# A change to a kernel

A Trainium2 kernel in raw Bass. Each change is traced through the code before it is run; then its result is given, and at the end why.

## The inputs

From the reference program:

~~~python
kernel_name = 'mk_adj_ffn_d2_adj_r2_12b235'
~~~

The reference program's inputs, by name, type and shape:

~~~text
x: float32 [2048, 128]
adj: int32 [2048, 2048]
L0_gnn_Wq: float32 [128, 128]
L0_gnn_bq: float32 [128]
L0_gnn_Wk: float32 [128, 128]
L0_gnn_bk: float32 [128]
L0_gnn_Wv: float32 [128, 128]
L0_gnn_bv: float32 [128]
L0_ffn_router_w: float32 [8, 128]
L0_ffn_w1: float32 [8, 128, 128]
L0_ffn_b1: float32 [8, 128]
L0_ffn_w2: float32 [8, 128, 128]
L0_ffn_b2: float32 [8, 128]
L1_gnn_W: float32 [128, 128]
L1_gnn_a: float32 [256, 1]
L1_ffn_Wg: float32 [128, 8]
L1_ffn_bg: float32 [8]
L1_ffn_bias: float32 [8]
L1_ffn_W1: float32 [8, 128, 256]
L1_ffn_b1: float32 [8, 256]
L1_ffn_W2: float32 [8, 256, 128]
L1_ffn_b2: float32 [8, 128]
~~~

## The kernel

This version passes the check below. Parts that the changes do not touch are left out, as marked.

~~~python
import concourse.bass as bass
from concourse import mybir
from contextlib import ExitStack
P = 128
N = 2048
D = 128
TILES = N // P
GROUP = 4
GROUPS = TILES // GROUP
PAIR = 2
GW = GROUP * P
CHUNKS = N // GW
EXPERTS = 8
# ... lines 14 to 18 left out
def two_layer_graph_moe(nc, a, out):
# ... lines 20 to 22 left out
    with ctx:
# ... lines 24 to 27 left out
        x = sb("x", [P, TILES, D])
# ... lines 29 to 37 left out
        mask_all = sb("mask_all", [P, TILES, N], bf16)
        z = sb("z", [P, 2, N])
        pT = sb("pT", [P, 2, TILES, PAIR * P])
        v = sb("v", [P, TILES, D])
# ... lines 42 to 74 left out
        neg_a = sb("neg_a", [P, TILES])
# ... lines 76 to 81 left out
        gates = sb("gates", [P, TILES, EXPERTS])
        gate_slot = sb("gate_slot", [P, GROUP, EXPERTS])
        gt = {n: sb(f"gt_{n}", [P, GROUP, EXPERTS])
              for n in ("logit", "w1", "first", "rest", "w2", "second")}
        gm = {n: sb(f"gm_{n}", [P, GROUP]) for n in ("max", "at1", "max2", "at2", "sum", "e2", "gate1", "gate2")}
        cT = sb("cT", [EXPERTS, GW])
        bank = [ctx.enter_context(nc.psum_tensor(f"bank{i}", [P, GW], f32)) for i in range(8)]
# ... lines 89 to 100 left out
        def need(eng, s, n):
            if isinstance(n, int) and n <= 0:
                return
            eng.wait_ge(s, n)
        def held(who, eng, *waits):
            for s, n in waits:
                need(eng, s, n)
            if any(not isinstance(n, int) for _, n in waits):
                eng.sem_inc(resumed[who], 1)
# ... lines 110 to 127 left out
        pre = NormChain("pre", 0)
        post = NormChain("post", GROUPS)
        att_neg = post.xn
        def norm_stats(dve, ch, i, g, *ready):
            held("dve", dve, (ch.aggregated, GROUP * i), *ready)
# ... lines 133 to 152 left out
        def norm_turn(pe, ch, i, b, *bank_free):
            held("pe", pe, (ch.centred, GROUP * i + GROUP), *bank_free)
            for u in range(GROUP):
                mm = pe.transpose(bank[b][:, u * P:(u + 1) * P], ch.xn[:, u, :], ident[:, :])
            mm.then_inc(ch.turned, 1)
# ... lines 158 to 164 left out
        first = {n: sb(f"first_{n}", shape) for n, shape in
                 (("stats", [P, TILES, 6]), ("mv", [P, TILES, 2]), ("var", [P, TILES]), ("rstd", [P, TILES]))}
        first_xn = (post.xn, pre.xn)
# ... lines 168 to 175 left out
        def first_stats_dve(dve, g):
            dve.wait_ge(x_loaded[g], 16)
            for n in tiles_in(g):
                dve.bn_stats(first["stats"][:, n, :], x[:, n, :]).then_inc(post.stats_done, 1)
            dve.wait_ge(post.stats_done, GROUP * (g + 1))
            for n in tiles_in(g):
                dve.bn_aggr(first["mv"][:, n, :], first["stats"][:, n, :]).then_inc(post.aggregated, 1)
        def first_rstd_gp(gp, g):
            mine = slice(GROUP * g, GROUP * (g + 1))
            gp.wait_ge(post.aggregated, GROUP * (g + 1))
            gp.tensor_scalar(first["var"][:, mine], first["mv"][:, mine, 1], EPS, None, ALU.add)\
              .then_inc(post.var_done, 1)
            gp.wait_ge(post.var_done, g + 1)
            gp.tensor_tensor(first["rstd"][:, mine], first["var"][:, mine], minus_half[:, :], ALU.pow)\
              .then_inc(post.rstd_done, 1)
        def first_centre_dve(dve, g):
# ... lines 192 to 194 left out
            for n in tiles_in(g):
                dve.tensor_scalar(first_xn[g % 2][:, n % GROUP, :], x[:, n, :], first["mv"][:, n, 0:1],
                                  first["rstd"][:, n:n + 1], ALU.subtract, ALU.mult).then_inc(post.centred, 1)
# ... lines 198 to 249 left out
        class Attention:
            def __init__(self, name):
                self.s = {k: sem(f"{name}_{k}") for k in ("mask_loaded0", "mask_loaded1", "mask_made", "mask_kept0", "mask_kept1", "adj_loaded0",
                          "adj_loaded1", "scores_ready",
                          "masked", "max_negated", "exp_done", "turned", "spilled0",
                          "spilled1", "inverted", "out_ready", "out_copied", "out_turned", "normed",
                          "neg_done", "neg_exp", "added", "x_done", "bent_ready", "summed")}
        at = [Attention("att0"), Attention("att1")]
        STEPS = TILES // 2
        QUARTERS = TILES // 4
# ... lines 260 to 293 left out
        def masked_max0(dve, A, g, u):
# ... lines 295 to 303 left out
            dve.tensor_reduce(neg_max[:, w:w + 1], mx4[:, w, :], AX.X, ALU.max, negate=True)\
# ... lines 305 to 338 left out
        def spill(eng, who, A, g, u, quarters=range(QUARTERS)):
            n, pair = GROUP * g + u, 2 * g + u // 2
            for q in quarters:
                if SPILLS[A is at[1]][q] != who:
# ... lines 343 to 351 left out
        def invert_dve(dve, A, g, u):
            n, pair = GROUP * g + u, 2 * g + u // 2
            held("dve", dve, (A.s["exp_done"], n + 1), (A.s["normed"], PAIR * (pair - 1)))
            dve.reciprocal(rinv[:, u:u + 1], rowsum[:, u:u + 1]).then_inc(A.s["inverted"], 1)
        def values_pe(pe, A, pair, w, part, parts):
            if part == 0:
                held("pe", pe, (A.s["spilled0"], 2 * PAIR * (pair + 1)), (A.s["spilled1"], 2 * PAIR * (pair + 1)))
            step = TILES // parts
            for j in range(part * step, part * step + step):
                mm = pe.matmul(bank[6 + w][:, 0:PAIR * P], v[:, j, :], pT[:, w, j, :],
                               start=j == 0, stop=j == TILES - 1)
# ... lines 363 to 376 left out
        def elu_start_dve(dve, A, pair, w):
            held("dve", dve, (A.s["out_turned"], pair + 1), (A.s["inverted"], PAIR * (pair + 1)))
            mine = slice(PAIR * w, PAIR * w + PAIR)
            for t in range(PAIR):
                dve.tensor_scalar(att[:, PAIR * w + t, :], bank[6 + w][:, t * P:(t + 1) * P],
                                  rinv[:, PAIR * w + t:PAIR * w + t + 1], None, ALU.mult)\
                   .then_inc(A.s["normed"], 1)
            held("dve", dve, (A.s["normed"], PAIR * (pair + 1)))
            dve.tensor_scalar(att_neg[:, mine, :], att[:, mine, :], 0.0, None, ALU.min).then_inc(A.s["neg_done"], 1)
            dve.scalar_tensor_tensor(pair_x(pair), att[:, mine, :], 0.0, pair_x(pair), ALU.max, ALU.add)\
               .then_inc(A.s["added"], 1)
# ... lines 388 to 391 left out
        def elu_end_dve(dve, A, pair, w):
            held("dve", dve, (A.s["neg_exp"], pair + 1), (A.s["added"], pair + 1))
# ... lines 394 to 397 left out
        ct_ready, ct_copied, b2_ready, b2_added = sem("ct_ready"), sem("ct_copied"), sem("b2_ready"), sem("b2_added")
        gates_kept, skip_added = sem("gates_kept"), sem("skip_added")
        GATE_STEPS = 18
        def gates_pe(pe, layer, i, g, b):
            held("pe", pe, (pre.lo_done, i + 1))
# ... lines 403 to 410 left out
        def gate_dve(dve, layer, i, g, b, k):
# ... lines 412 to 419 left out
                    ins = dve.tensor_scalar(T["logit"], lg, 1.0 / WSCALE, None, ALU.mult)
                else:
                    ins = dve.scalar_tensor_tensor(T["logit"], lg, 1.0 / WSCALE,
                                                   gbias[:, :].unsqueeze(1).broadcast_to([P, GROUP, EXPERTS]),
                                                   ALU.mult, ALU.add)
            elif k == 1:
                after(1)
                ins = dve.tensor_reduce(M["max"], T["logit"], AX.X, ALU.max)
            elif k == 2:
                after(2)
                ins = dve.tensor_tensor(T["logit"], T["logit"], wide(gm["max"]), ALU.subtract)
            elif k == 3:
                after(3)
                ins = dve.scalar_tensor_tensor(T["w1"], T["logit"], 0.0, orders, ALU.is_equal, ALU.mult)
            elif k == 4:
                after(4)
                ins = dve.tensor_reduce(M["at1"], T["w1"], AX.X, ALU.max)
            elif k == 5:
                after(5)
                ins = dve.tensor_tensor(T["first"], orders, wide(gm["at1"]), ALU.is_equal)
            elif k == 6:
                after(6)
                ins = dve.scalar_tensor_tensor(T["rest"], T["first"], -3.0e38, T["logit"], ALU.mult, ALU.add)
            elif k == 7:
                after(7, (gate_exp, i))
                ins = dve.tensor_reduce(M["max2"], T["rest"], AX.X, ALU.max)
            elif k == 8:
                after(8)
                ins = dve.tensor_tensor(T["w2"], T["rest"], wide(gm["max2"]), ALU.is_equal)
            elif k == 9:
                after(9)
                ins = dve.tensor_tensor(T["w2"], T["w2"], orders, ALU.mult)
            elif k == 10:
                after(0, (gate_exp, i + 1))
                ins = dve.tensor_scalar(M["sum"], M["e2"], 1.0, None, ALU.add)
            elif k == 11:
                after(10)
                ins = dve.tensor_reduce(M["at2"], T["w2"], AX.X, ALU.max)
            elif k == 12:
                after(11)
                ins = dve.reciprocal(M["gate1"], M["sum"])
            elif k == 13:
                after(12)
                ins = dve.tensor_tensor(T["second"], orders, wide(gm["at2"]), ALU.is_equal)
            elif k == 14:
                after(13)
                ins = dve.tensor_tensor(M["gate2"], M["e2"], M["gate1"], ALU.mult)
            elif k == 15:
                after(13)
                ins = dve.tensor_tensor(T["first"], T["first"], wide(gm["gate1"]), ALU.mult)
            elif k == 16:
                after(15)
                ins = dve.tensor_tensor(T["second"], T["second"], wide(gm["gate2"]), ALU.mult)
            elif k == 17:
                after(17, (ct_ready, i))
                ins = dve.tensor_tensor(gate_slot[:, :, :], T["first"], T["second"], ALU.add)
            else:
                after(17, (gates_kept, i))
                dve.tensor_tensor(gates[:, bass.ts(g, GROUP), :], T["first"], T["second"], ALU.add)\
                   .then_inc(gates_kept, 1)
                return
            ins.then_inc(gate_step, 1)
        def gates_act(act, i):
            held("act", act, (gate_step, GATE_STEPS * i + 8))
            act.activation(gm["e2"][:, :], gm["max2"][:, :], ACT.Exp).then_inc(gate_exp, 1)
        def bias2_turn_pe(pe, i, b):
            held("pe", pe, (gate_step, GATE_STEPS * (i + 1)))
            for u in range(GROUP):
                mm = pe.transpose(bank[b][0:EXPERTS, u * P:(u + 1) * P], gate_slot[:, u, :], ident[:, :])
            mm.then_inc(ct_ready, 1)
        def bias2_act(act, i, b):
            held("act", act, (ct_ready, i + 1), (b2_ready, i))
            act.activation(cT[:, :], bank[b][0:EXPERTS, :], ACT.Copy).then_inc(ct_copied, 1)
        def bias2_pe(pe, layer, i, b):
            held("pe", pe, (ct_copied, i + 1))
            for u in range(GROUP):
                mm = pe.matmul(bank[b][:, u * P:(u + 1) * P], cT[:, u * P:(u + 1) * P],
                               (b2a, b2b)[layer][:, :], start=True, stop=True)
            mm.then_inc(b2_ready, 1)
        def skip_gp(gp, i, g):
# ... lines 500 to 507 stand in the diff
        class Experts:
            def __init__(self, name, halves):
# ... lines 510 to 516 stand in the diff
                self.added = sem(f"{name}_added")
        ex = [Experts("exp0", 1), Experts("exp1", 2)]
        def expert_w1(layer, s, e, k):
            return w1a[:, s, e, :] if layer == 0 else w1b[s][:, (2 * e + k) * P:(2 * e + k + 1) * P]
        def expert_w2(layer, e, k):
            return w2a[:, e, :] if layer == 0 else w2b[:, (2 * e + k) * D:(2 * e + k + 1) * D]
        def hidden_pe(pe, layer, i, g, e):
            X = ex[layer]
            for k in range(X.halves):
# ... lines 526 to 532 stand in the diff
                mm.then_inc(X.hidden, 1)
        def fire_act(act, layer, g, e):
            X = ex[layer]
            for k in range(X.halves):
                m = X.m * g + X.halves * e + k
                r = (X.halves * e + k) % H_RING
                held("act", act, (X.hidden, m + 1),
                     (X.mixed_in, EXPERTS * g + e + 1 - H_RING // X.halves))
                b = (X.halves * e + k) % X.hidden_banks
# ... lines 542 to 552 stand in the diff
                    mm = pe.matmul(bank[b][:, u * P:(u + 1) * P], hid[r][:, u * P:(u + 1) * P],
                                   expert_w2(layer, e, k), start=k == 0, stop=k == X.halves - 1)
            mm.then_inc(X.mixed_in, 1)
        def add_dve(dve, layer, i, g, e, u):
            X = ex[layer]
# ... lines 558 to 566 stand in the diff
        b_ready, b_done, a_ready, a_done = sem("b_ready"), sem("b_done"), sem("a_ready"), sem("a_done")
        def wh_pe(pe, g):
            held("pe", pe, (post.lo_done, GROUPS + g + 1))
            for u in range(GROUP):
                for n, (s, t) in enumerate(SPLIT3):
                    mm = pe.matmul(bank[6][:, u * P:(u + 1) * P], xT[:, g, s, u * P:(u + 1) * P],
                                   wa[:, t, :], start=n == 0, stop=n == 2)
            mm.then_inc(wh_ready, 1)
        def wh_act(act, g):
            held("act", act, (wh_ready, g + 1))
            act.activation(v[:, bass.ts(g, GROUP), :], tiles_of(6), ACT.Copy, scale=1.0 / WSCALE)\
               .then_inc(wh_done, 1)
        def whT_pe(pe, g):
            held("pe", pe, (wh_done, g + 1))
            for n, (s, t) in enumerate(SPLIT3):
                mm = pe.matmul(bank[6][:, :], wa[:, s, :], xT[:, g, t, :], start=n == 0, stop=n == 2)
            mm.then_inc(whT_ready, 1)
        def whT_act(act, g):
            held("act", act, (whT_ready, g + 1))
            act.activation(whT[:, :], bank[6][:, :], ACT.Copy, scale=1.0 / WSCALE).then_inc(whT_done, 1)
        def b_pe(pe, g):
            held("pe", pe, (whT_done, g + 1))
            pe.matmul(bank[6][:, :], a2rep[:, :], whT[:, :], start=True, stop=True).then_inc(b_ready, 1)
        def b_act(act, g):
            held("act", act, (b_ready, g + 1))
            act.activation(bcast_b[:, bass.ts(g, GW)], bank[6][:, :], ACT.Copy).then_inc(b_done, 1)
        def a_pe(pe, g):
            held("pe", pe, (b_done, g + 1))
            for u in range(GROUP):
                mm = pe.matmul(bank[6][:, u:u + 1], whT[:, u * P:(u + 1) * P], acol[:, 0:1],
                               start=True, stop=True)
            mm.then_inc(a_ready, 1)
        def a_act(act, g):
            held("act", act, (a_ready, g + 1))
            act.activation(neg_a[:, bass.ts(g, GROUP)], bank[6][:, 0:GROUP], ACT.Copy, scale=-(1.0 - SLOPE))\
               .then_inc(a_done, 1)
        early_splits = [
            (w_raw, wq[:, 0, :, :], wq[:, 1, :, :]),
            (g_raw[:, 0, :], g0[:, 0, :], g0[:, 1, :]),
            (g_raw[:, 1, :], g1[:, 0, :], g1[:, 1, :]),
            (wa_raw, wa[:, 0, :], wa[:, 1, :]),
            (w1a_raw, w1a[:, 0, :, :], w1a[:, 1, :, :]),
        ]
        late_splits = [(w1b_raw, w1b[0], w1b[1])]
        N_EARLY = len(early_splits)
        def split_act(act, splits):
            for raw, hi, lo in splits:
                act.activation(hi, raw, ACT.Copy, scale=WSCALE).then_inc(split_hi, 1)
        def split_dve(dve, splits, base):
            for n, (raw, hi, lo) in enumerate(splits):
                dve.wait_ge(split_hi, base + n + 1)
                dve.scalar_tensor_tensor(lo, raw, WSCALE, hi, ALU.mult, ALU.subtract).then_inc(split_lo, 1)
        FIRST_BANK, PRE_BANK, POST_BANK = 3, 7, 6
        def before(g, u, pairs):
            pair, w = 2 * g + u // 2 - pairs, (u // 2 + pairs) % 2
            return pair, w, not (isinstance(pair, int) and pair < 0)
        def attention_pe(pe, layer):
            A = at[layer]
            i = GROUPS * layer
            def body(g, last):
                for u in range(GROUP):
                    if layer == 0 and not (last and u == GROUP - 1):
                        scores_pe(pe, A, g + (u + 1) // GROUP, (u + 1) % GROUP)
                    pair, w, there = before(g, u, 2)
                    if there and u % 2 == 0:
                        turn_back_pe(pe, A, pair, w)
                    pair, w, there = before(g, u, 1)
                    for q in range(QUARTERS):
                        turn_pe(pe, A, g, u, q)
                        if there:
                            values_pe(pe, A, pair, w, QUARTERS * (u % 2) + q, PAIR * QUARTERS)
            if layer == 0:
                pe.wait_ge(q_lo, GROUPS)
                pe.wait_ge(k_lo, GROUPS)
                pe.wait_ge(v_done, GROUPS)
                scores_pe(pe, A, 0, 0)
            else:
                pe.wait_ge(wh_done, GROUPS)
            body(0, False)
            with pe.Fori(1, GROUPS - 1) as g:
                body(g, False)
            body(GROUPS - 1, True)
            norm_turn(pe, pre, i, FIRST_BANK, *[(A.s["masked"], CHUNKS * TILES)] * (layer == 0))
            pairs = TILES // PAIR
            values_pe(pe, A, pairs - 1, 1, 0, 4)
            turn_back_pe(pe, A, pairs - 2, 0)
            gates_pe(pe, layer, i, 0, FIRST_BANK)
# ... lines 654 to 656 left out
            bias2_turn_pe(pe, i, FIRST_BANK)
            turn_back_pe(pe, A, pairs - 1, 1)
            bias2_pe(pe, layer, i, FIRST_BANK)
        def attention_dve(dve, layer):
            A = at[layer]
            i = GROUPS * layer
            def body(g, last):
                for u in range(GROUP):
                    if layer == 1:
                        spill(dve, "dve", A, g, u, (0,))
                    if not (last and u == GROUP - 1):
                        (masked_max0, masked_max1)[layer](dve, A, g + (u + 1) // GROUP, (u + 1) % GROUP)
                    spill(dve, "dve", A, g, u, range(layer, QUARTERS))
                    pair, w, there = before(g, u, 2)
                    if there:
                        (elu_start_dve, elu_end_dve)[u % 2](dve, A, pair, w)
                    invert_dve(dve, A, g, u)
                    if layer == 1 and last and u == 1:
                        split_dve(dve, late_splits, N_EARLY)
                    if layer == 0 and not (last and u + 2 >= GROUP):
                        mask_dve(dve, A, g + (u + 2) // GROUP, (u + 2) % GROUP)
                    if last and u == 1:
                        norm_stats(dve, pre, i, 0, (A.s["x_done"], PAIR))
            (masked_max0, masked_max1)[layer](dve, A, 0, 0)
            if layer == 0:
                split_dve(dve, early_splits[1:], 1)
                dve.wait_ge(consts_made, 3 + EXPERTS)
                dve.wait_ge(rest_loaded, 128)
                dve.tensor_scalar(a2rep[:, :], ident[:, :], 0.0, acol[:, 1:2], ALU.mult, ALU.add)\
                   .then_inc(bias_made, 1)
                dve.tensor_tensor(gbias[:, :], gbias[:, :], gbias2[:, :], ALU.add).then_inc(bias_made, 1)
                dve.wait_ge(bias_made, 3)
            body(0, False)
            with dve.Fori(1, GROUPS - 1) as g:
                body(g, False)
            body(GROUPS - 1, True)
            norm_lo(dve, pre, i, 0, FIRST_BANK)
            pairs = TILES // PAIR
            elu_start_dve(dve, A, pairs - 2, 0)
            for k in range(GATE_STEPS + 1):
                gate_dve(dve, layer, i, 0, FIRST_BANK, k)
                if k == 9:
                    elu_end_dve(dve, A, pairs - 2, 0)
            elu_start_dve(dve, A, pairs - 1, 1)
            bias2_dve(dve, layer, i, 0, FIRST_BANK)
            elu_end_dve(dve, A, pairs - 1, 1)
        def attention_act(act, layer):
            A = at[layer]
            i = GROUPS * layer
            def bend(g, u, last):
                if layer == 1 and not (last and u + 2 >= GROUP):
                    bend_act(act, A, g + (u + 2) // GROUP, (u + 2) % GROUP)
            def body(g, last):
                for u in range(GROUP):
                    pair, w, there = before(g, u, 2)
                    if there and u % 2 == 0:
                        out_act(act, A, pair, w)
                    bend(g, u, last)
                    spill(act, "act", A, g, u)
                    if not (last and u == GROUP - 1):
                        exp_act(act, A, g + (u + 1) // GROUP, (u + 1) % GROUP)
                    if layer == 1 and last and u == 0:
                        act.wait_ge(late_w_loaded, 32)
                        split_act(act, late_splits)
                    if there and u % 2 == 0:
                        elu_act(act, A, pair, w)
            if layer == 1:
                act.wait_ge(a_done, GROUPS)
                act.wait_ge(b_done, GROUPS)
                bend_act(act, A, 0, 0)
                bend_act(act, A, 0, 1)
            exp_act(act, A, 0, 0)
            body(0, False)
            with act.Fori(1, GROUPS - 1) as g:
                body(g, False)
            body(GROUPS - 1, True)
            norm_hi(act, pre, i, 0, FIRST_BANK)
            pairs = TILES // PAIR
            out_act(act, A, pairs - 2, 0)
            elu_act(act, A, pairs - 2, 0)
            gates_act(act, i)
# ... lines 738 to 765 stand in the diff
            if step == 0:
                read_out = [(a_done, j)] if isinstance(j, int) else []
                norm_turn(pe, post, GROUPS + j, POST_BANK, (at[0].s["normed"], TILES), *read_out)
            if step == 1:
                wh_pe(pe, j)
            if step == 2:
                whT_pe(pe, j)
            if step == 3:
                b_pe(pe, j)
            if step == 4:
                a_pe(pe, j)
        def post_act(act, j, step):
            if step == 0:
                norm_hi(act, post, GROUPS + j, j, POST_BANK)
            if step == 1:
                wh_act(act, j)
            if step == 2:
                whT_act(act, j)
            if step == 3:
                b_act(act, j)
            if step == 4:
                a_act(act, j)
        def post_dve(dve, j, step):
            if step == -2:
                norm_stats(dve, post, GROUPS + j, j, (ex[0].added, GROUP * EXPERTS * (j + 1)))
            if step == 1:
                norm_lo(dve, post, GROUPS + j, j, POST_BANK)
        def experts_act(act, layer, g, first, last):
            i, j = GROUPS * layer + g, g - 1
            for e in range(EXPERTS + 1):
# ... lines 796 to 822 stand in the diff
                    for u in range(GROUP):
                        add_dve(dve, layer, i, g, e, u)
                        slot = GROUP * (e - GATES_AT) + u
                        if not last and slot >= 0:
                            for k in range((GATE_STEPS + 1) * slot // SLOTS, (GATE_STEPS + 1) * (slot + 1) // SLOTS):
                                gate_dve(dve, layer, i + 1, g + 1, PRE_BANK, k)
        def over_groups(eng, body):
            body(0, True, False)
            with eng.Fori(1, GROUPS - 1) as g:
                body(g, False, False)
            body(GROUPS - 1, False, True)
        block = ctx.enter_context(nc.Block())
        @block.sync
        def _(sp):
            for t in range(GROUPS):
                sp.dma_start(x[:, GROUP * t:GROUP * t + GROUP, :],
                             a["x"][GW * t:GW * (t + 1), :].rearrange("(u p) d -> p u d", p=P)).then_inc(x_loaded[t], 16)
            A = at[0]
            adj_load(sp, A, 0, 0)
            adj_load(sp, A, 0, 1)
            def stream(g, last):
                for u in range(GROUP):
                    mask_keep(sp, A, g, u)
                    if not (last and u + 2 >= GROUP):
                        adj_load(sp, A, g + (u + 2) // GROUP, (u + 2) % GROUP)
            stream(0, False)
            with sp.Fori(1, GROUPS - 1) as g:
                stream(g, False)
            stream(GROUPS - 1, True)
            for s in (A.s["mask_kept0"], A.s["mask_kept1"]):
                sp.wait_ge(s, 16 * STEPS)
            sp.wait_ge(A.s["masked"], CHUNKS * TILES)
            A = at[1]
            def replay(g):
                for u in range(GROUP):
                    mask_load(sp, A, g, u)
            replay(0)
            replay(1)
            for s in (A.s["mask_loaded0"], A.s["mask_loaded1"]):
                sp.wait_ge(s, 16 * LATE_TILES // 2)
            sp.dma_start(w1b_raw, a["w1b"][:, :]).then_inc(late_w_loaded, 16)
            sp.dma_start(w2b, a["w2b"][:, :]).then_inc(late_w_loaded, 16)
            with sp.Fori(2, GROUPS) as g:
                replay(g)
            stored = sem("stored")
            for g in range(GROUPS):
                sp.wait_ge(ex[1].added, GROUP * EXPERTS * (g + 1))
                sp.dma_start(out[GW * g:GW * (g + 1), :].rearrange("(u p) d -> p u d", p=P),
                             x[:, GROUP * g:GROUP * g + GROUP, :]).then_inc(stored, 16)
            sp.wait_ge(stored, 16 * GROUPS)
        @block.gpsimd
        def _(gp):
            gp.memset(minus_half[:, :], -0.5).then_inc(consts_made, 1)
            gp.memset(ident[:, :], 0.0).then_inc(consts_made, 1)
            for e in range(EXPERTS):
                gp.memset(order[:, :, e], float(EXPERTS - e)).then_inc(consts_made, 1)
            gp.wait_ge(consts_made, 2 + EXPERTS)
            gp.affine_select(out=ident[:, :], in_=ident[:, :], compare_op=ALU.not_equal, fill=1.0, base=0,
                             pattern=[[-1, P]], channel_multiplier=1).then_inc(consts_made, 1)
            for g in range(GROUPS):
                first_rstd_gp(gp, g)
            def pre_gp(layer, g):
                norm_rstd(gp, pre, GROUPS * layer + g)
                norm_centre_gp(gp, pre, GROUPS * layer + g, g)
                if layer == 0:
                    skip_gp(gp, g, g)
            def post_gp(j):
                norm_rstd(gp, post, GROUPS + j)
                norm_centre_gp(gp, post, GROUPS + j, j)
            pre_gp(0, 0)
            pre_gp(0, 1)
            with gp.Fori(1, GROUPS - 1) as g:
                pre_gp(0, g + 1)
                post_gp(g - 1)
            post_gp(GROUPS - 2)
            post_gp(GROUPS - 1)
            gp.wait_ge(b_done, GROUPS)
            A = at[1]
            for u in range(GROUP):
                sum_gp(gp, A, 0, u)
            with gp.Fori(1, GROUPS) as g:
                for u in range(GROUP):
                    sum_gp(gp, A, g, u)
            with gp.Fori(0, GROUPS) as g:
                pre_gp(1, g)
        @block.scalar
        def _(act):
            for dst, name in ((w_raw, "wqkv"), (bq[:, :], "bq"), (bk[:, :], "bk")):
                act.dma_start(dst, a[name]).then_inc(qkv_w_loaded, 16)
            act.dma_start(bvb[:, :], a["bv"].partition_broadcast(P)).then_inc(qkv_w_loaded, 16)
            for dst, name in ((g_raw[:, 0, :], "router"), (g_raw[:, 1, :], "wg"), (wa_raw, "wa"),
                              (w1a_raw, "w1a")):
                act.dma_start(dst, a[name]).then_inc(w1a_loaded, 16)
            for dst, name in ((w2a[:, :, :], "w2a"), (b1a[:, :], "b1a"), (b1b[:, :], "b1b"), (b2a[:, :], "b2a"),
                              (b2b[:, :], "b2b"), (acol[:, :], "acol")):
                act.dma_start(dst, a[name]).then_inc(rest_loaded, 16)
            for dst, name in ((gbias[:, :], "bg"), (gbias2[:, :], "gate_bias")):
                act.dma_start(dst, a[name].partition_broadcast(P)).then_inc(rest_loaded, 16)
            act.wait_ge(qkv_w_loaded, 64)
            split_act(act, early_splits[:1])
            first_hi_act(act, 0)
            first_hi_act(act, 1)
            for g in range(GROUPS):
                if g + 2 < GROUPS:
                    first_hi_act(act, g + 2)
                qkv_act(act, g)
# ... lines 929 to 940 stand in the diff
            pe.wait_ge(consts_made, 3 + EXPERTS)
            pe.wait_ge(split_lo, 1)
            first_turn_pe(pe, 0)
            first_turn_pe(pe, 1)
            for g in range(GROUPS):
                if g + 2 < GROUPS:
# ... lines 947 to 959 stand in the diff
            for g in range(GROUPS):
                first_stats_dve(dve, g)
            dve.wait_ge(qkv_w_loaded, 64)
            dve.tensor_scalar(bqs[:, :], bq[:, :], QSCALE, None, ALU.mult).then_inc(bias_made, 1)
            split_dve(dve, early_splits[:1], 0)
            first_centre_dve(dve, 0)
            first_centre_dve(dve, 1)
            first_lo_dve(dve, 0)
            first_centre_dve(dve, 2)
            for g in range(GROUPS):
                if g + 1 < GROUPS:
                    first_lo_dve(dve, g + 1)
                if g + 3 < GROUPS:
                    first_centre_dve(dve, g + 3)
                if g == 0:
                    mask_dve(dve, at[0], 0, 0)
                    mask_dve(dve, at[0], 0, 1)
                qkv_dve(dve, g)
            attention_dve(dve, 0)
            over_groups(dve, lambda *at_g: experts_dve(dve, 0, *at_g))
            for step in range(-2, 5):
                post_dve(dve, GROUPS - 1, step)
            attention_dve(dve, 1)
            over_groups(dve, lambda *at_g: experts_dve(dve, 1, *at_g))
def kernel(**inputs):
    import numpy as np
    import concourse.bacc as bacc
    from concourse import mybir
    from concourse.bass_utils import run_bass_kernel_spmd
    i = {k: np.asarray(v) for k, v in inputs.items()}
    E, Dm = i["L0_ffn_w1"].shape[0], i["x"].shape[1]
    halves = i["L1_ffn_W1"].shape[2] // Dm
    laid = {
        "x": i["x"],
        "adj": i["adj"],
        "wqkv": np.stack([i["L0_gnn_Wq"].T, i["L0_gnn_Wk"].T, i["L0_gnn_Wv"].T], axis=1),
        "bq": i["L0_gnn_bq"][:, None],
        "bk": i["L0_gnn_bk"][:, None],
        "bv": i["L0_gnn_bv"],
        "router": i["L0_ffn_router_w"].T,
        "w1a": i["L0_ffn_w1"].transpose(1, 0, 2),
        "b1a": i["L0_ffn_b1"].T,
        "w2a": i["L0_ffn_w2"].transpose(1, 0, 2),
        "b2a": i["L0_ffn_b2"],
        "wa": i["L1_gnn_W"],
        "acol": i["L1_gnn_a"].reshape(2, Dm).T,
        "wg": i["L1_ffn_Wg"],
        "bg": i["L1_ffn_bg"],
        "gate_bias": i["L1_ffn_bias"],
        "w1b": i["L1_ffn_W1"].transpose(1, 0, 2).reshape(Dm, E * halves * Dm),
        "b1b": i["L1_ffn_b1"].reshape(E, halves, Dm).transpose(2, 0, 1).reshape(Dm, E * halves),
        "w2b": i["L1_ffn_W2"].reshape(E, halves, Dm, Dm).transpose(2, 0, 1, 3).reshape(Dm, E * halves * Dm),
        "b2b": i["L1_ffn_b2"],
    }
    nc = bacc.Bacc("TRN2", target_bir_lowering=False, num_devices=1, dynamic_dma_scratch_size=4096)
    arrays, aps = {}, {}
    for name, array in laid.items():
        array = np.ascontiguousarray(array)
        arrays[f"in_{name}"] = array
        aps[name] = nc.dram_tensor(f"in_{name}", array.shape, mybir.dt.from_np(array.dtype), kind="ExternalInput").ap()
    out = nc.dram_tensor("out_0", i["x"].shape, mybir.dt.float32, kind="ExternalOutput").ap()
    two_layer_graph_moe(nc, aps, out)
    r = run_bass_kernel_spmd(nc, [arrays], core_ids=[0])
    return r.results[0]["out_0"]
~~~

## The check

Each version is built for the chip and then run in the instruction-level simulator with its race detector on. The run must end, and the outputs must be finite and agree with the reference within bounds. A version can fail by a data race, a semaphore race, a deadlock, NaN or inf, wrong values, a read of memory that it has not written, or a refusal by the build. The simulator fills memory that was never written with NaN and refuses most reads of bytes that still belong to an earlier tile.

## Change 1, to the kernel above

~~~diff
--- before.py
+++ after.py
@@ -500,8 +500,8 @@
             held("gp", gp, (pre.centred, GROUP * (i + 1)))
             gp.tensor_tensor(x[:, bass.ts(g, GROUP), :], x[:, bass.ts(g, GROUP), :], pre.xn[:, :, :], ALU.add)\
                .then_inc(skip_added, 1)
-        def bias2_dve(dve, layer, i, g, b):
-            held("dve", dve, (b2_ready, i + 1), (skip_added, g + 1 if layer == 0 else GROUPS))
+        def bias2_dve(dve, layer, i, g, b, *x_ready):
+            held("dve", dve, (b2_ready, i + 1), *x_ready, (skip_added, g + 1 if layer == 0 else GROUPS))
             dve.tensor_tensor(x[:, bass.ts(g, GROUP), :], x[:, bass.ts(g, GROUP), :], tiles_of(b), ALU.add)\
                .then_inc(b2_added, 1)
         hid = [pT[:, 0, 2 * r:2 * r + 2, :].rearrange("p t n -> p (t n)") for r in range(H_RING)]
@@ -510,7 +510,7 @@
                 self.halves = halves
                 self.m = EXPERTS * halves
                 self.hidden_banks = 2 * halves
-                self.output_banks = 6 - self.hidden_banks
+                self.output_banks = 4 - halves
                 self.hidden = sem(f"{name}_hidden")
                 self.fired = sem(f"{name}_fired")
                 self.mixed_in = sem(f"{name}_mixed_in")
@@ -526,7 +526,7 @@
                 m = X.m * g + X.halves * e + k
                 b = (X.halves * e + k) % X.hidden_banks
                 held("pe", pe, (pre.lo_done, i + 1), (X.fired, m + 1 - X.hidden_banks),
-                     *[(b2_added, i + 1)] * (isinstance(g, int) and g == 0))
+                     *[(b2_added, i + 1)] * (isinstance(g, int) and g == 0 and b == FIRST_BANK))
                 for n, (s, t) in enumerate(SPLIT3):
                     mm = pe.matmul(bank[b][:, :], expert_w1(layer, s, e, k), xT[:, g, t, :],
                                    start=n == 0, stop=n == 2)
@@ -542,11 +542,18 @@
                 act.activation(hid[r], bank[b][:, :], (ACT.Gelu, ACT.Relu)[layer],
                                bias=(b1a[:, e:e + 1], b1b[:, 2 * e + k:2 * e + k + 1])[layer],
                                scale=1.0 / WSCALE).then_inc(X.fired, 1)
+        def output_bank(X, e):
+            return X.hidden_banks + e % X.output_banks
+        def bank_before(X, e):
+            if e >= X.output_banks:
+                return e - X.output_banks
+            return max(o for o in range(EXPERTS) if output_bank(X, o) == output_bank(X, e)) - EXPERTS
         def mix_pe(pe, layer, g, e):
             X = ex[layer]
+            b = output_bank(X, e)
             held("pe", pe, (X.fired, X.m * g + X.halves * (e + 1)),
-                 (X.added, GROUP * (EXPERTS * g + e + 1 - X.output_banks)))
-            b = X.hidden_banks + e % X.output_banks
+                 (X.added, GROUP * (EXPERTS * g + bank_before(X, e) + 1)),
+                 *[(b2_added, GROUPS * layer + 1)] * (isinstance(g, int) and g == 0 and b == FIRST_BANK))
             for u in range(GROUP):
                 for k in range(X.halves):
                     r = (X.halves * e + k) % H_RING
@@ -558,9 +565,11 @@
             if u == 0:
                 ready = [(X.mixed_in, EXPERTS * g + e + 1), (X.added, GROUP * (EXPERTS * g + e))]
                 if e == 0:
-                    ready += [(b2_added, i + 1), (gates_kept, i + 1)]
+                    ready += [(gates_kept, i + 1), (b2_added, i), (skip_added, g + 1 if layer == 0 else GROUPS)]
+                if e == BIAS_AT + 2:
+                    ready += [(b2_added, i + 1)]
                 held("dve", dve, *ready)
-            b, n = X.hidden_banks + e % X.output_banks, GROUP * g + u
+            b, n = output_bank(X, e), GROUP * g + u
             dve.scalar_tensor_tensor(x[:, n, :], bank[b][:, u * P:(u + 1) * P],
                                      gates[:, n, e:e + 1], x[:, n, :], ALU.mult, ALU.add).then_inc(X.added, 1)
         wh_ready, wh_done, whT_ready, whT_done = sem("wh_ready"), sem("wh_done"), sem("whT_ready"), sem("whT_done")
@@ -738,28 +747,33 @@
             out_act(act, A, pairs - 1, 1)
             bias2_act(act, i, FIRST_BANK)
             elu_act(act, A, pairs - 1, 1)
-        GATES_AT = 4
+        GATES_AT = 5
         SLOTS = GROUP * (EXPERTS - GATES_AT)
+        BIAS_AT = 2
+        BIAS_BANK = (5, 6)
+        AHEAD = 2
         def experts_pe(pe, layer, g, first, last):
             i, j = GROUPS * layer + g, g - 1
             post_on = layer == 0 and not first
             def beside(e):
                 if not last:
                     if e == 3:
-                        norm_turn(pe, pre, i + 1, PRE_BANK, (b2_added, i + 1), (at[layer].s["normed"], TILES))
+                        norm_turn(pe, pre, i + 1, PRE_BANK, (at[layer].s["normed"], TILES))
                     if e == GATES_AT:
                         gates_pe(pe, layer, i + 1, g + 1, PRE_BANK)
-                    if e == EXPERTS:
-                        bias2_turn_pe(pe, i + 1, PRE_BANK)
-                        bias2_pe(pe, layer, i + 1, PRE_BANK)
+                if not first:
+                    if e == BIAS_AT:
+                        bias2_turn_pe(pe, i, BIAS_BANK[layer])
+                    if e == BIAS_AT + 1:
+                        bias2_pe(pe, layer, i, BIAS_BANK[layer])
                 if post_on:
                     post_pe(pe, j, e - 4)
             for e in range(EXPERTS):
                 beside(e)
-                if e + 1 < EXPERTS:
-                    hidden_pe(pe, layer, i, g, e + 1)
+                if e + AHEAD < EXPERTS:
+                    hidden_pe(pe, layer, i, g, e + AHEAD)
                 elif not last:
-                    hidden_pe(pe, layer, i + 1, g + 1, 0)
+                    hidden_pe(pe, layer, i + 1, g + 1, e + AHEAD - EXPERTS)
                 mix_pe(pe, layer, g, e)
             beside(EXPERTS)
         def post_pe(pe, j, step):
@@ -796,27 +810,27 @@
                 if not last:
                     if e == 3:
                         norm_hi(act, pre, i + 1, g + 1, PRE_BANK)
-                    if e == 6:
+                    if e == 7:
                         gates_act(act, i + 1)
-                    if e == EXPERTS:
-                        bias2_act(act, i + 1, PRE_BANK)
+                if not first and e == BIAS_AT:
+                    bias2_act(act, i, BIAS_BANK[layer])
                 if layer == 0 and not first:
                     post_act(act, j, e - 4)
                 if e < EXPERTS:
-                    if e + 1 < EXPERTS:
-                        fire_act(act, layer, g, e + 1)
+                    if e + AHEAD < EXPERTS:
+                        fire_act(act, layer, g, e + AHEAD)
                     elif not last:
-                        fire_act(act, layer, g + 1, 0)
+                        fire_act(act, layer, g + 1, e + AHEAD - EXPERTS)
         def experts_dve(dve, layer, g, first, last):
             i, j = GROUPS * layer + g, g - 1
             for e in range(EXPERTS + 1):
                 if not last:
                     if e == 0:
                         norm_stats(dve, pre, i + 1, g + 1, (at[layer].s["x_done"], PAIR * (g + 2)))
-                    if e == 3:
+                    if e == 4:
                         norm_lo(dve, pre, i + 1, g + 1, PRE_BANK)
-                    if e == EXPERTS:
-                        bias2_dve(dve, layer, i + 1, g + 1, PRE_BANK)
+                if not first and e == BIAS_AT + 2:
+                    bias2_dve(dve, layer, i, g, BIAS_BANK[layer], (ex[layer].added, GROUP * (EXPERTS * g + e)))
                 if layer == 0 and not first:
                     post_dve(dve, j, e - 4)
                 if e < EXPERTS:
@@ -929,12 +943,14 @@
             act.wait_ge(w1a_loaded, 64)
             split_act(act, early_splits[1:])
             attention_act(act, 0)
-            fire_act(act, 0, 0, 0)
+            for e in range(AHEAD):
+                fire_act(act, 0, 0, e)
             over_groups(act, lambda *at_g: experts_act(act, 0, *at_g))
             for step in range(5):
                 post_act(act, GROUPS - 1, step)
             attention_act(act, 1)
-            fire_act(act, 1, 0, 0)
+            for e in range(AHEAD):
+                fire_act(act, 1, 0, e)
             over_groups(act, lambda *at_g: experts_act(act, 1, *at_g))
         @block.tensor
         def _(pe):
@@ -947,13 +963,15 @@
                     first_turn_pe(pe, g + 2)
                 qkv_pe(pe, g)
             attention_pe(pe, 0)
-            hidden_pe(pe, 0, 0, 0, 0)
+            for e in range(AHEAD):
+                hidden_pe(pe, 0, 0, 0, e)
             over_groups(pe, lambda *at_g: experts_pe(pe, 0, *at_g))
             for step in range(5):
                 post_pe(pe, GROUPS - 1, step)
             attention_pe(pe, 1)
             pe.wait_ge(split_lo, N_EARLY + 1)
-            hidden_pe(pe, 1, GROUPS, 0, 0)
+            for e in range(AHEAD):
+                hidden_pe(pe, 1, GROUPS, 0, e)
             over_groups(pe, lambda *at_g: experts_pe(pe, 1, *at_g))
         @block.vector
         def _(dve):
~~~

### Trace

**1. The diff, hunk by hunk.**
- `bias2_dve` gains `*x_ready` waits.
- `output_banks` goes from `6 - hidden_banks` to `4 - halves`: 4 to 3 in layer 0 (banks 2, 3, 4), 2 unchanged in layer 1 (banks 4, 5).
- `hidden_pe` waits on `b2_added` only for bank 3.
- `output_bank` and `bank_before` are new, and `mix_pe` waits on `X.added` through them and on `b2_added` for bank 3.
- `add_dve` at e=0 waits `b2_added >= i` (was i+1) and `skip_added`; at e=4 it waits `b2_added >= i+1`.
- `GATES_AT` goes 4 to 5; `BIAS_AT=2`, `BIAS_BANK=(5, 6)` and `AHEAD=2` are new.
- The bias of group g moves from the end of group g-1 in bank 7 into group g: PE at e=2 and 3, ACT at e=2, DVE at e=4.
- `norm_turn` loses `(b2_added, i+1)`. `norm_lo` moves from e=3 to 4, `gates_act` from e=6 to 7.
- The prologues issue two hidden and two fire steps.

**2. Output bank rotation.** In layer 0, e=0..7 use banks 2,3,4,2,3,4,2,3. The next group's e=0 (bank 2) last met e=6, e=1 (bank 3) met e=7, and e=2 (bank 4) met e=5. `bank_before` gives -2, -1, -3. For g=1, e=0 the wait is `4*(8-2+1) = 28`, which is the seventh expert's adds; e=1 gives 32 and e=2 gives 24. For e>=3 it is e-3. Layer 1 gives -2 and -1, then e-2. Every reused bank waits for its exact reader.

**3. Are hidden writes safe without `b2_added` in group 0?** Layer 0 hidden banks are 0 and 1. PE has already waited `masked >= CHUNKS*TILES` in `norm_turn` for the score banks. `values_pe` waits all of `spilled0` and `spilled1` for the last pair, so spill reads have finished. `FIRST_BANK` is 3: layer 0 meets it in mix e=1, which waits `b2_added >= 1`; layer 1 meets it in hidden e=1, k=1, which waits `b2_added >= 5`. Those imply that the bias and gate readers of bank 3 are done.

**4. The hidden ring.** `hid` lies in `pT[:, 0]`. `fire_act` waits `X.hidden`, incremented by matmuls behind all `values_pe` on PE. The Trainium skill's TensorE page says matmuls start and complete in program order, so the last reads of `pT` precede the write.

**5. Bank 7 without the dropped wait.** Group g's `norm_turn(i+1)` at e=3 writes bank 7. Its last reader for g>=1 was gate step 0 of index i. PE passed `bias2_turn_pe(i)` at e=2, which waits `gate_step >= 18*(i+1)`, covering that read. For g=0 the previous reader was `elu_start_dve` on bank 6+w=7, and `normed >= 16` remains. Then `gates_pe` at e=5 waits `lo_done`.

**6. The new bias bank.** Layer 0 uses bank 5, outside 0-4, 6 and 7. Layer 1 uses bank 6; hidden and output take 0-5. The post work that uses bank 6 belongs to layer 0, and the attention read of bank 6 precedes the layer 1 gate steps on DVE. Does the next group's turn overwrite unread bias? Turn i+1 waits `gate_step` for i+1, and those steps run at DVE e>=5, after add e=4 waited `b2_added >= i+1`. `gate_slot` survives: step 17 for i+1 waits `ct_ready >= i+1`, which is the turn of i. `cT` is rewritten only after `b2_ready >= i`.

**7. x updates in groups 1 to 3.** `bias2_dve` at e=4 waits `added >= 4*(8g+4)`, so experts 0-3 have landed. Add e=4 waits `b2_added >= i+1`. Add e=0 now waits `skip_added >= g+1` in layer 0 and `>= GROUPS` in layer 1, replacing the order the earlier bias gave. Each of groups 1, 2, 3 gets one bias, the last one included because the test is `not first`. Post statistics and stores wait the full 32 adds of a group, hence the bias too.

**8. Group 0's first add: is the bias visible?** `bias2_dve` at the end of `attention_dve` writes x tiles 0-3. Add e=0 in group 0 waits `b2_added >= 0` in layer 0 and `>= 4` in layer 1, neither of which names that write. `gates_kept` was met earlier, and `mixed_in >= 1` does not depend on it either, since hidden 0 and mix 0 avoid bank 3. So no direct wait remains.

What lies between is `elu_end_dve`, then `norm_stats` of group 1. Its body is left out. `first_stats_dve` shows the pattern: `bn_stats ... .then_inc`, a DVE wait on `stats_done`, then `bn_aggr`. `bn_aggr` needs the new statistics, so such a wait on a later DVE instruction is expected. The Trainium skill's PSUM page says the VectorE queue is strict FIFO and that engine-attached updates fire at completion. A completed later `bn_stats` then places the bias before the add. The VectorE page also says that one intervening DVE op removed the stale read it measured. This closes on indirect order; the risk is that the detector might want the direct wait.

**9. Gate cycle.** There are 12 slots for 19 steps. Step 7 falls in slot 5 (e=6, u=1), step 10 in slot 6 (e=6, u=2). `gates_act` at ACT e=7 needs eight steps, and DVE reaches those before it blocks on `gate_exp`. ACT first needs fire(g+1, 0), hence PE hidden at e=6. That waits `lo_done` from DVE e=4 and, in layer 0, `fired >= 8g+7`, which is expert 6 at ACT e=4. If the ring also requires mix 6, that mix needs adds of expert 3 (layer 0) or 4 (layer 1), done before the block. Even a layer 1 ring demand for mix 7 needs only adds of expert 5. `H_RING` is left out, but neither case closes a cycle.

**10. Look-ahead and bias cycle.** Hidden e+2 waits fire(e) in layer 0 (`m+1-2`) and the halves of expert e in layer 1 (`m+1-4`), issued two ACT trips earlier. At PE e=2 the turn waits gate steps of the previous group, whose adds need only mixes already issued. ACT e=2 copies, PE e=3 multiplies after `norm_turn`, whose statistics came at DVE e=0, and DVE e=4 adds. On gpsimd, `pre_gp(0, g+1)` precedes `post_gp(g-1)`, matching DVE e=0 then e=2. At the last group nothing looks ahead past e=7.

**11. Forecast.** Banks, values and progress all close on printed waits. The riskiest access is group 0's add at e=0 reading x after `bias2_dve`, ordered by the intervening `norm_stats` chain on the same FIFO engine and not by `b2_added`. A race report there is possible but less likely than a pass.

Verdict before the run: it passes the check (chance of passing: 72 in 100).

### Result

The version passed the check.

## Why change 1 passed

A near version failed with a data race:

~~~text
PsumBankConflict: PSUM bank conflict (core 0): DVE READ(bank2) and the earlier PE WRITE(bank2) both use PSUM bank 2, partitions 0-31, and nothing orders them: the earlier instruction is PE instruction #789 and engine DVE is only synchronized with PE instructions through #775.
Prior Instruction I-2485 :  PE Matmult out=[dt.float32@bank2_set+384:[[512, 128], [1, 128]]] in=[dt.float32@w2a_set:[[1024, 128], [1, 128]], dt.float32@pT_set+384:[[8192, 128], [1, 128]]] start_tensor_calc=True stop_tensor_calc=True tile_size=(128, 128) tile_position=(0, 0)  update:S[exp0_mixed_in]++1
[cut]
~~~

From that version to this one:

~~~diff
--- before.py
+++ after.py
@@ -543,11 +543,15 @@
                                bias=(b1a[:, e:e + 1], b1b[:, 2 * e + k:2 * e + k + 1])[layer],
                                scale=1.0 / WSCALE).then_inc(X.fired, 1)
-        def output_bank(layer, g, e):
-            return e % ex[layer].output_banks
+        def output_bank(X, e):
+            return X.hidden_banks + e % X.output_banks
+        def bank_before(X, e):
+            if e >= X.output_banks:
+                return e - X.output_banks
+            return max(o for o in range(EXPERTS) if output_bank(X, o) == output_bank(X, e)) - EXPERTS
         def mix_pe(pe, layer, g, e):
             X = ex[layer]
-            b = X.hidden_banks + output_bank(layer, g, e)
+            b = output_bank(X, e)
             held("pe", pe, (X.fired, X.m * g + X.halves * (e + 1)),
-                 (X.added, GROUP * (EXPERTS * g + e + 1 - X.output_banks)),
+                 (X.added, GROUP * (EXPERTS * g + bank_before(X, e) + 1)),
                  *[(b2_added, GROUPS * layer + 1)] * (isinstance(g, int) and g == 0 and b == FIRST_BANK))
             for u in range(GROUP):
@@ -566,5 +570,5 @@
                     ready += [(b2_added, i + 1)]
                 held("dve", dve, *ready)
-            b, n = X.hidden_banks + output_bank(layer, g, e), GROUP * g + u
+            b, n = output_bank(X, e), GROUP * g + u
             dve.scalar_tensor_tensor(x[:, n, :], bank[b][:, u * P:(u + 1) * P],
                                      gates[:, n, e:e + 1], x[:, n, :], ALU.mult, ALU.add).then_inc(X.added, 1)
~~~

The place most easily broken is layer 0's output rotation. `self.output_banks = 4 - halves` gives three banks (2, 3, 4) for eight experts, and 8 is not a multiple of 3. Experts 0, 3 and 6 use bank 2, so expert 0 of group 1 overwrites what expert 6 of group 0 left there.

The near version waited for `GROUP * (EXPERTS * g + e + 1 - X.output_banks)`. At g=1, e=0 that is 4·(8+1−3) = 24, which covers adds only through expert 5. PE could then write bank 2 while DVE still had expert 6 to read. Expert 1 waited for 28 where expert 7 in bank 3 needs 32. Expert 2 waited for 32 where 24 suffices.

The message fits: a PE write to bank 2 at +384, from the start of `w2a` and updating `exp0_mixed_in`, is expert 0, u=3. The group (likely 1) and the read (likely expert 6's add) are not named.

`bank_before` returns −2, −1 and −3 for these experts, so the waits become 28, 32 and 24. Layer 1 has two banks, which divide eight, so both formulas agree there.

The need for each wait follows from the code. That DVE and PE must be ordered on one bank and quadrant comes from the message, and the Trainium skill's PSUM page agrees. The near version on a chip: not run.

The trace in hindsight. The forecast was right. Step 2 decided it: 28, 32 and 24 recount correctly, and the near version's run shows what the first prevents.

Step 8 is false for layer 1: "`mixed_in >= 1` does not depend on it either, since hidden 0 and mix 0 avoid bank 3. So no direct wait remains." There the prologue issues hidden 1 before mix 0, and hidden 1 with k=1 uses bank 3 and waits `b2_added >= 5`, so `mixed_in >= 1` implies the bias. For layer 0 the statement holds (hidden banks 0, 1, 0, then bank 2).

Step 8 also guessed at the left-out body of `norm_stats`. The pass settles its doubt only for this detector. Step 9 allowed for the unprinted `H_RING`. Step 11 therefore overstates with "all close on printed waits", since that body and `H_RING` are not printed, and its "not by `b2_added`" is false for layer 1 as in step 8.

To carry over. When a ring's size changes so that it no longer divides the items per group while the index restarts each group, recompute the last user of each slot across the group boundary; "item minus ring size" then names the wrong one.
